# A change to a kernel

A Trainium2 kernel in raw Bass. Each change is traced through the code before it is run; then its result is given, and at the end why.

## The inputs

From the reference program:

~~~python
kernel_name = 'mk_seq_postln_d1_jaxref_r4_957358'
_drawn_inputs = setup_inputs
def setup_inputs(seed: int=0):
    np.random.seed(seed)
    _w = jnp.asarray
    def _L0_attn_setup():
        import jax, jax.numpy as jnp
        import numpy as np
        N_HEAD = 16
        def _rope_cos_sin(T, D):
            half = D // 2
            i = jnp.arange(half, dtype=jnp.float32)
            alpha = 1.0 / 10000.0 ** (2.0 * i / D)
            ang = jnp.arange(T, dtype=jnp.float32)[:, None] * alpha
            return (jnp.cos(ang), jnp.sin(ang))
        def _apply_rope(t, cos, sin):
            half = t.shape[-1] // 2
            xr, xi = (t[..., :half], t[..., half:])
            return jnp.concatenate([xr * cos - xi * sin, xr * sin + xi * cos], axis=-1)
        key = jax.random.key(seed)
        ks = jax.random.split(key, 5)
        B, T, C = (4, 512, 256)
        s = 0.02
        x = jax.random.normal(ks[0], (B, T, C), jnp.float32)
        wq = jax.random.normal(ks[1], (C, C), jnp.float32) * s
        wk = jax.random.normal(ks[2], (C, C), jnp.float32) * s
        wv = jax.random.normal(ks[3], (C, C), jnp.float32) * s
        wp = jax.random.normal(ks[4], (C, C), jnp.float32) * s
        zb = jnp.zeros((C,), jnp.float32)
        return {'x': x, 'wq': wq, 'bq': zb, 'wk': wk, 'bk': zb, 'wv': wv, 'bv': zb, 'wp': wp, 'bp': zb}
    _L0_attn_in = _L0_attn_setup()
    def _L0_ffn_setup():
        import jax, jax.numpy as jnp
        import numpy as np
        TOP_K = 8
        NUM_EXPERTS = 32
        HIDDEN = 256
        EXPERT_DIM = 128
        key = jax.random.key(seed)
        k1, k2, k3, k4 = jax.random.split(key, 4)
        hidden_states = jax.random.normal(k1, (1, 512, HIDDEN), dtype=jnp.float32)
        gate_w = jax.random.normal(k2, (NUM_EXPERTS, HIDDEN), dtype=jnp.float32) * 0.02
        gate_up_w = jax.random.normal(k3, (NUM_EXPERTS, 2 * EXPERT_DIM, HIDDEN), dtype=jnp.float32) * 0.02
        down_w = jax.random.normal(k4, (NUM_EXPERTS, HIDDEN, EXPERT_DIM), dtype=jnp.float32) * 0.02
        return {'hidden_states': hidden_states, 'gate_w': gate_w, 'gate_up_w': gate_up_w, 'down_w': down_w}
    _L0_ffn_in = _L0_ffn_setup()
    _d = {'L0_attn_x': _L0_attn_in['x'], 'L0_attn_wq': _L0_attn_in['wq'], 'L0_attn_bq': _L0_attn_in['bq'], 'L0_attn_wk': _L0_attn_in['wk'], 'L0_attn_bk': _L0_attn_in['bk'], 'L0_attn_wv': _L0_attn_in['wv'], 'L0_attn_bv': _L0_attn_in['bv'], 'L0_attn_wp': _L0_attn_in['wp'], 'L0_attn_bp': _L0_attn_in['bp'], 'L0_ffn_gate_w': _L0_ffn_in['gate_w'], 'L0_ffn_gate_up_w': _L0_ffn_in['gate_up_w'], 'L0_ffn_down_w': _L0_ffn_in['down_w']}
    _x0 = _d['L0_attn_x']
    _d['L0_attn_x'] = jax.random.normal(jax.random.fold_in(jax.random.key(seed), 1), (16, 512, 256), dtype=_x0.dtype)
    del _x0
    return _d
def setup_inputs(seed=0):
    import zlib
    import numpy as np
    out = dict(_drawn_inputs(seed))
    spreads = {'L0_attn_bq': (0.0, 0.8),
     'L0_attn_bk': (0.0, 0.8),
     'L0_attn_bv': (0.0, 0.1),
     'L0_attn_bp': (0.0, 0.1)}
    factors = {'L0_attn_wq': 8.0,
     'L0_attn_wk': 8.0,
     'L0_attn_wv': 4.666,
     'L0_ffn_gate_w': 8.0,
     'L0_ffn_gate_up_w': 8.0,
     'L0_ffn_down_w': 8.0}
    for name, (base, spread) in spreads.items():
        noise = np.random.default_rng([zlib.crc32(name.encode()), seed]).standard_normal(out[name].shape)
        drawn = base * np.exp(spread * noise) if base else spread * noise
        out[name] = jnp.asarray(drawn.astype(out[name].dtype))
    for name, factor in factors.items():
        out[name] = (out[name] * factor).astype(out[name].dtype)
    return out
~~~

## The kernel

This version passes the check below. Parts that the changes do not touch are left out, as marked.

~~~python
from contextlib import ExitStack
import numpy as np
import concourse.bass as bass
import concourse.mybir as mybir
F32 = mybir.dt.float32
BF16 = mybir.dt.bfloat16
F16 = mybir.dt.float16
I32 = mybir.dt.int32
ALU = mybir.AluOpType
ACT = mybir.ActivationFunctionType
AX = mybir.AxisListType
P = 128
B, T, C = 16, 512, 256
H, D = 16, 16
E, F, TOPK = 32, 128, 8
NT = T // P
NC = C // P
NQ = H // 4
HALF = D // 2
EPS = 1e-5
# ... lines 21 to 23 left out
DV = D + 1
# ... lines 25 to 40 left out
SLOT_NORM = (20, 21, 22)
SLOT_X1 = (24, 25)
SLOT_SPLIT = 26
# ... lines 44 to 51 stand in the diff
LE = STEPS // NQ
PLACES = [(4, 0), (4, 2), (5, 0), (5, 2), (6, 0), (6, 2), (7, 0), (7, 2), (0, 0), (0, 2), (1, 0)]
MSLOT = {at: m for m, at in enumerate(PLACES)}
MHALF = 4
# ... lines 56 to 62 stand in the diff
NDUMMY = 32
NROW = [E * rs + NDUMMY * BLK for rs in RS]
MB = GMAX * T // BLK
NSLOT = [((hi - lo) * T * TOPK // BLK + E) // 2 for lo, hi in GROUPS]
SLOT0 = [sum(NSLOT[:g]) for g in range(NG + 1)]
# ... lines 68 to 94 stand in the diff
def table_of(i):
    return [g for g, (lo, hi) in enumerate(GROUPS) if hi == i]
# ... lines 97 to 103 stand in the diff
def prep_step(i, e):
    if e % LE != PREP_K:
# ... lines 106 to 110 left out
def odd_plan():
    bank, at = {}, [0]
# ... lines 113 to 118 left out
        for half in range(2):
# ... lines 120 to 125 left out
    for m, (k, place) in enumerate(PLACES):
        if k >= MHALF:
            take(0, "max", 1, m)
    for i in range(B + 2):
        for e in range(STEPS):
# ... lines 131 to 158 left out
            if prep_step(i, e):
# ... lines 160 to 163 left out
                if stage == 1 and p in (2, 3):
                    take(i, "fin", p - 2)
    return bank
ODD_BANK = odd_plan()
# ... lines 168 to 180 stand in the diff
        def sem(name):
            return ctx.enter_context(nc.semaphore(name))
        gu_hi = sb("gu_hi", [P, E, NC, 2, F], F16)
# ... lines 184 to 198 left out
        identh = sb("identh", [P, P], F16)
        maskq = sb("maskq", [P, P], BF16)
        maskk = sb("maskk", [P, P], BF16)
        before = sb("before", [P, P], BF16)
# ... lines 203 to 205 left out
        tcol, st2 = [tiny[:, 0:6], tiny[:, 40:46]], tiny[:, 6:12]
        mv2, ve2, rs2 = tiny[:, 12:16].rearrange("p (r k) -> p r k", r=2), tiny[:, 16:18], tiny[:, 18:20]
        sm, ve, rs, rinv, rc = tiny[:, 20:24], tiny[:, 24:28], tiny[:, 28:32], tiny[:, 32:34], tiny[:, 34:36]
        nb = tiny[:, 36:40]
        rcb = sb("rcb", [P, C])
        mhalf = sb("mhalf", [P, NT])
# ... lines 212 to 214 left out
        qs = sb("qs", [P, 3, 4, T], BF16)
        ks = sb("ks", [P, 3, 4, T], BF16)
        vx = sb("vx", [P, 2 * VW])
        pT = [sb("pT0", [P, 4, T]), sb("pT1", [P, 4, T - P])]
        work = sb("work", [P, 3 * T])
        xin = sb("xin", [P, NT, C])
        xTden = sb("xTden", [P, NC, T])
        ynum = sb("ynum", [P, NC, T])
        den = sb("den", [P, H * T // P])
        qf = sb("qf", [P, 2, T])
        pbuf = sb("pbuf", [P, 2, 3, T], BF16)
        yev = sb("yev", [P, T])
# ... lines 227 to 230 left out
        x1 = sb("x1", [P, NT, C])
        x1T = sb("x1T", [P, NC, T])
        eq = x1T[:, :, :].rearrange("p a t -> p (a t)")
# ... lines 234 to 241 left out
        le = lg
        val = lg2
# ... lines 244 to 257 stand in the diff
        mgu = prep[:, 3 * C + E:3 * C + 3 * E].rearrange("p (e m) -> p e m", e=E)
        mx2 = prep[:, 3 * C + 3 * E:3 * C + 3 * E + 4].rearrange("p (r m) -> p r m", r=2)
# ... lines 260 to 273 stand in the diff
        s_cst = sem("s_cst")
        s_wnat = sem("s_wnat")
        s_row = [sem("s_row0"), sem("s_row1")]
        s_drow = [sem("s_drow0"), sem("s_drow1")]
        s_set = sem("s_set")
# ... lines 279 to 291 left out
        s_st = sem("s_st"); s_exp = sem("s_exp"); s_pv = sem("s_pv"); s_yv = sem("s_yv")
        s_yw = sem("s_yw"); s_yd = sem("s_yd"); s_dn = sem("s_dn"); s_rw = sem("s_rw")
        s_xr = sem("s_xr"); s_yn = sem("s_yn"); s_yr = sem("s_yr"); s_prj = sem("s_prj")
        s_ln1 = sem("s_ln1"); s_rs1 = sem("s_rs1"); s_nb = sem("s_nb"); s_bmm = sem("s_bmm"); s_bias = sem("s_bias"); s_x1 = sem("s_x1"); s_x1s = sem("s_x1s")
        s_x1t = sem("s_x1t"); s_x1T = sem("s_x1T"); s_gt = sem("s_gt"); s_ve = sem("s_ve")
        s_rt = sem("s_rt"); s_le = sem("s_le"); s_rank = sem("s_rank"); s_val = sem("s_val"); s_idx = sem("s_idx"); s_w8 = sem("s_w8")
        s_scat = sem("s_scat"); s_tail = sem("s_tail")
        s_tcomp = sem("s_tcomp"); s_ttr = sem("s_ttr"); s_tab = sem("s_tab")
        s_hi = sem("s_hi"); s_lo = sem("s_lo")
        s_xs = [sem(f"s_xs{k}") for k in range(NXR)]
# ... lines 302 to 316 stand in the diff
                eng.wait_ge(s, value)
        def has(i, lo, hi):
            return lo <= i <= hi
# ... lines 320 to 332 left out
        def along(v, n):
            return v.rearrange("p (m o) -> p m o", o=1).to_broadcast([P, v.shape[1], n])
# ... lines 335 to 339 left out
        class Table:
            def __init__(self, eng, row, top):
                self.eng, self.row, self.top = eng, row, top
                self.regs = [eng.alloc_register(f"block_{row}_{k}") for k in range(NREG)]
# ... lines 344 to 351 stand in the diff
                self.eng.load(self.regs[0:count], tab[self.row:self.row + 1, n:n + count])
                for k in range(count):
                    self.values[n + k] = self.eng.snap(self.regs[k], min_val=0, max_val=self.top[g])
            def __call__(self, n):
                if n not in self.values:
                    self.load(n)
                return self.values[n]
        block = ctx.enter_context(nc.Block())
        @block.sync
        def _(sp):
            for dst, src in ((ident[:, :], ident_h), (cosT[:, :], cos_t), (sinT[:, :], sin_t)):
                sp.dma_start(dst, src).then_inc(s_cst, 16)
            for dst, src in ((bqc, bq), (bkc, bk)):
                for r in range(2):
                    sp.dma_start(dst[:, r:r + 1], src.rearrange("(h r j o) -> r h j o", h=H, r=2, o=1)[r]).then_inc(s_cst, 16)
            for kc in range(NC):
                sp.dma_start(bvc[:, kc:kc + 1], bv.rearrange("(n p o) -> n p o", p=P, o=1)[kc]).then_inc(s_cst, 16)
            sp.dma_start(bias[:, :], bp.rearrange("(o c) -> o c", o=1).to_broadcast([P, C])).then_inc(s_cst, 16)
# ... lines 370 to 375 stand in the diff
                                 src.rearrange("(h r j) c -> r h j c", h=H, r=2)[r]).then_inc(s_wnat, 16)
# ... lines 377 to 379 left out
            for e in range(2):
# ... lines 381 to 387 stand in the diff
                    wait(sp, s_qkw, 192 * (b + 1))
                wait(sp, s_st, 16 * (m - 2))
                for n, dst in enumerate((qs, ks)):
# ... lines 391 to 407 left out
            def reciprocals_in(b):
# ... lines 409 to 412 left out
                for c in range(NC):
                    src = rec_dram[b][8 * c:8 * c + 8, :].rearrange("h (o t) -> h o t", o=1).to_broadcast([8, D, T])
# ... lines 415 to 420 left out
            def write_parts(b, n):
                runs = (((0, 3, 0), (3, 2, 0), (5, 1, 0)), ((0, 3, 0), (3, 2, 1), (5, 1, 2)))[n]
                wait(sp, s_pp, 2 * b + n + 1)
                dst = parts_dram[b, n].rearrange("(p r a) t -> r p a t", r=2, a=6)
                for half in range(2):
                    for at, count, part in runs:
                        src = pbuf[:, half, part:part + count, :] if n == 0 else \
# ... lines 428 to 434 stand in the diff
                    wait(sp, s_tab, g + 1)
                if e % NREG == 0:
# ... lines 437 to 443 stand in the diff
                g = GROUP_OF[n // 2]
                if n == 2 * SLOT0[g]:
                    wait(sp, s_scat, 512 * GROUPS[g][1])
# ... lines 447 to 471 stand in the diff
                if e == SLOT_DEN:
# ... lines 473 to 489 left out
            for i in range(NB):
                nxt = has(i, 0, NB - 2)
                for e in range(STEPS):
# ... lines 493 to 499 left out
                            write_parts(i + 1, n)
# ... lines 501 to 506 stand in the diff
                i, e = NB + k // STEPS, k % STEPS
# ... lines 508 to 532 stand in the diff
                wait(pool, s_p1t, 2 * b)
                pool.dma_start(xin[:, :, :], x[b].rearrange("(n p) c -> p n c", p=P)).then_inc(s_xin, 16)
            def rsqrt(b):
                wait(pool, s_ln1, LN * b + LN)
                nc.gpsimd.tensor_scalar(ve[:, :], mv[:, :, 1], 1.0, EPS, ALU.mult, ALU.add).then_inc(s_ve, 1)
                wait(pool, s_ve, b + 1)
                nc.gpsimd.tensor_tensor(rs[:, :], ve[:, :], mhalf[:, :], ALU.pow).then_inc(s_rs1, 1)
            def store_x1(b):
                wait(pool, s_x1, NT * (b + 1))
                pool.dma_start(x1_dram[b].rearrange("(n p) c -> p n c", p=P), x1[:, :, :]).then_inc(s_x1s, 16)
# ... lines 543 to 594 stand in the diff
            class Odd:
# ... lines 596 to 748 left out
            expert = Table(pe, 0, [E - 1] * NG)
            def block_turn(n):
# ... lines 751 to 753 left out
                wait(pe, s_xs[r], 16 * (n // NXR + 1))
                if n < 2:
                    wait(pe, *odd.last[k])
                wait(pe, s_xe, n - 1)
                o = ps[:, k, :].bitcast(F16)
# ... lines 759 to 765 stand in the diff
                k = bank[s % 2]
# ... lines 767 to 769 left out
                    pe.wait_ge(s_slo, E)
# ... lines 771 to 777 stand in the diff
                        return w[:, bass.ds(e, 1), kc, m, :].rearrange("p o f -> p (o f)")
                    last = hilo(ps[:, k, a * BLK:(a + 1) * BLK],
# ... lines 780 to 782 left out
            def down(s, a):
# ... lines 784 to 786 left out
                if n == 0:
                    wait(pe, s_yv, NQ * NB)
                elif n == 2 * TWO_Y:
# ... lines 790 to 796 stand in the diff
                    h_hi, h_lo = (h[:, r, a * BLK + m * P:a * BLK + (m + 1) * P] for h in (hh, hl))
# ... lines 798 to 875 left out
        def _(act):
            def actv(o, i, f, **k):
                return nc.scalar.activation(o, i, f, **k)
# ... lines 879 to 952 left out
            def exp(i, g, k, a):
# ... lines 954 to 957 left out
                actv(pT[s % 2][:, h, 0:n], ps[:, BANK_ST + h, 0:n], ACT.Exp,
                     scale=float(1.0 / np.sqrt(np.float32(D)))).then_inc(s_exp, 1)
# ... lines 960 to 970 left out
            expert = Table(act, 0, [E - 1] * NG)
            def block_copy(n):
                if n >= 2 * S:
                    return
# ... lines 975 to 982 stand in the diff
                for a in range(2):
                    actv(hf[:, s % 2, a * BLK:(a + 1) * BLK], ps[:, BANK_G[s % 2], a * BLK:(a + 1) * BLK], ACT.Tanh,
                         scale=mgh[:, bass.ds(expert(2 * s + a), 1)]).then_inc(s_th, 1)
            def upper(s):
                wait(act, s_t2, s + 1)
                wait(act, s_d, 2 * (s - 1))
                actv(hh[:, s % 2, :], hf[:, s % 2, :], ACT.Copy).then_inc(s_hh, 1)
            def rows_copy(n):
# ... lines 991 to 998 stand in the diff
            part_copy(0, 0, 1)
# ... lines 1000 to 1059 left out
        def _(dve):
# ... lines 1061 to 1064 left out
            V.tensor_copy(maskq[:, :], x1[:, 0, 0:P]).then_inc(s_set, 1)
            V.tensor_copy(maskk[:, :], x1[:, 1, 0:P]).then_inc(s_set, 1)
            V.tensor_scalar(before[:, :], x1[:, 0, 0:P], 0.0, None, ALU.is_lt).then_inc(s_set, 1)
            V.memset(ones[:, :], 1.0).then_inc(s_set, 1)
# ... lines 1069 to 1074 stand in the diff
            for kc in range(NC):
                V.tensor_copy(x1[:, 2 + kc, 0:P], bvc[:, kc:kc + 1].to_broadcast([P, P])).then_inc(s_set, 1)
            dve.wait_ge(s_set, N_SET)
# ... lines 1078 to 1105 left out
                    V.tensor_reduce(rinv[:, :], ps[:, odd_bank("fin", 0), 0:C].rearrange("p (m f) -> p m f", m=NC), axis=AX.X,
                                    op=ALU.max).then_inc(s_mid, 1)
# ... lines 1108 to 1202 left out
            def router_weights(b):
                n = [WT * b]
                def step(ins):
                    n[0] += 1
                    ins.then_inc(s_w8, 1)
                    wait(dve, s_w8, n[0])
                wait(dve, s_le, b + 1)
# ... lines 1210 to 1228 stand in the diff
                    n[0] += 1
                    ins.then_inc(s_tcomp, 1)
                    wait(dve, s_tcomp, n[0])
# ... lines 1232 to 1241 left out
                elif part == 1:
                    for k in range(5):
                        src, dst = cum[k % 2], cum[1 - k % 2]
# ... lines 1245 to 1289 left out
            def times_up(s):
                wait(dve, s_u, s + 1)
                wait(dve, s_t1, s + 1)
                V.scalar_tensor_tensor(out=hf[:, s % 2, :], in0=hf[:, s % 2, :], scalar=0.125, in1=ps[:, BANK_U[s % 2], :],
                                       op0=ALU.mult, op1=ALU.mult).then_inc(s_t2, 1)
            def lower(s):
# ... lines 1296 to 1341 stand in the diff
            def divide(b, c):
                wait(dve, s_yd, 64 * (b + 1))
                V.tensor_tensor(ynum[:, c, :], ynum[:, c, :], xTden[:, c, :], ALU.mult).then_inc(s_yn, 1)
# ... lines 1345 to 1378 left out
            def end_of_batch(i, e):
# ... lines 1380 to 1392 left out
                    router_mask(i - 1)
# ... lines 1394 to 1401 stand in the diff
            for i in range(NB):
                for e in range(STEPS):
# ... lines 1404 to 1419 left out
                    if e > 0 and prep_step(i, e - 1):
# ... lines 1421 to 1440 stand in the diff
                if i <= NB + 1:
# ... lines 1442 to 1448 stand in the diff
    ang = np.arange(T, dtype=np.float32)[:, None] * alpha
    rows = np.tile(ang.T, (H, 1))
    cos_t, sin_t = np.cos(rows).astype(np.float32), np.sin(rows).astype(np.float32)
    r = np.arange(P)
# ... lines 1453 to 1462 stand in the diff
    import concourse.bacc as _bacc
    from concourse.bass_utils import run_bass_kernel_spmd as _run
# ... lines 1465 to 1472 left out
~~~

## The check

Each version is built for the chip and then run in the instruction-level simulator with its race detector on. The run must end, and the outputs must be finite and agree with the reference within bounds. A version can fail by a data race, a semaphore race, a deadlock, NaN or inf, wrong values, a read of memory that it has not written, or a refusal by the build. The simulator fills memory that was never written with NaN and refuses most reads of bytes that still belong to an earlier tile.

## Change 1, to the kernel above

~~~diff
--- before.py
+++ after.py
@@ -44,8 +44,7 @@
 SLOT_ROUTER = 26
 SLOT_RANK = 28
 SLOT_WEIGHTS = 29
-SLOT_MATCH = (10, 11, 18)
-SLOT_TABLE = 19
+SLOT_TABLE = 10
 SLOT_TABLE_OUT = 25
 SLOT_TAILS = 27
 STEPS = 32
@@ -56,7 +55,7 @@
 SPLIT, TURN, ROWS_K = (1, 2), (2, 2), 3
 PREP_K = 2
 BLK = 256
-GROUPS = ((0, 8), (8, 13), (13, 16))
+GROUPS = ((0, 12), (12, 16))
 NG = len(GROUPS)
 GMAX = max(hi - lo for lo, hi in GROUPS)
 RS = [(hi - lo) * T + BLK for lo, hi in GROUPS]
@@ -68,27 +67,33 @@
 S = SLOT0[-1]
 LAG = 2
 TWO_Y = 2 * STEPS
-COMBINE = ((SLOT0[1] + 4, SLOT0[2] + 2), (SLOT0[2] + 4, SLOT0[3] + 2), (SLOT0[3] + 4, SLOT0[3] + 16))
-NK = COMBINE[-1][1]
-NXR = 4
-NYG = 12
+RW = 2 * C + 2 * E + 16
+NJ = 4
+TILES = [(SLOT0[g + 1] + 5, SLOT0[g + 2] + 3) for g in range(NG - 1)] + [(S + 6, S + 10)]
+NK = TILES[-1][1]
+ADD_LAG = LAG + 1
+NXR = 14
+NXT = 4
+NYR = 6
 NACC = 4
 NREG = 8
 RT = 11
 VT = 7
-WT = 7
+WT = 4
 TPARTS = [-(-2 * n // P) for n in NSLOT]
 TB = [0]
 for parts in TPARTS:
     TB.append(TB[-1] + 13 + 9 * parts)
 def plan():
-    units_at = {}
-    for (lo, hi), (first, last) in zip(GROUPS, COMBINE):
-        units = list(range(lo * NT * TOPK, hi * NT * TOPK))
-        for k, n in enumerate(units):
-            units_at.setdefault(first + k * (last - first) // len(units), []).append(n)
-    return units_at
-UNITS_AT = plan()
+    tiles_at = {}
+    for (lo, hi), (first, last) in zip(GROUPS, TILES):
+        tiles = list(range(lo * NT, hi * NT))
+        for k, q in enumerate(tiles):
+            tiles_at.setdefault(first + k * (last - first) // len(tiles), []).append(q)
+    return tiles_at
+TILES_AT = plan()
+RA = [(hi - lo) * T + BLK for lo, hi in GROUPS]
+FILLS = [(g, j, n) for g in range(NG) for j in range(NJ) for n in range(RA[g] // (2 * P))]
 GROUP_OF = [g for g in range(NG) for _ in range(NSLOT[g])]
 def batch_group(b):
     return [g for g, (lo, hi) in enumerate(GROUPS) if lo <= b < hi][0]
@@ -97,7 +102,7 @@
 def y_bank(n):
     return (6, 7)[n % 2] if n // 2 >= TWO_Y else 7
 def y_on_vector(n):
-    return n % 2 == 1 and n // 2 + LAG < COMBINE[0][0]
+    return n % 2 == 1 and n // 2 + LAG < TILES[0][0]
 def max_group(i, e):
     n = NQ * i + e // LE + (2 if e % LE >= MHALF else 1)
     return n if n < NQ * B else None
@@ -168,13 +173,13 @@
 def odd_bank(*job):
     return ODD_BANK[job]
 def build(nc, x, wq, bq, wk, bk, wv, bv, wp, bp, gate_w, gate_up_w, down_w,
-          cos_t, sin_t, ident_h, mask_h, route_h, zeros_h, out, NB=B):
+          cos_t, sin_t, ident_h, mask_h, route_h, zeros_h, ids_h, out, NB=B):
     parts_dram = nc.dram_tensor("qk_parts", [B, 2, H * KS, T], BF16, kind="Internal").ap()
     att_dram = nc.dram_tensor("attention", [B, H, 2, D, T], F32, kind="Internal").ap()
     x1_dram = nc.dram_tensor("x1_scratch", [B, T, C], F32, kind="Internal").ap()
     rec_dram = nc.dram_tensor("reciprocals", [B, H, T], F32, kind="Internal").ap()
-    xsort = [nc.dram_tensor(f"x_sorted{k}", [NROW[k], 2 * C], F16, kind="Internal").ap() for k in range(NG)]
-    ysort = [nc.dram_tensor(f"y_sorted{k}", [NROW[k], C], I32, kind="Internal").ap() for k in range(NG)]
+    xsort = [nc.dram_tensor(f"x_sorted{k}", [NROW[k], RW], F16, kind="Internal").ap() for k in range(NG)]
+    yacc = [[nc.dram_tensor(f"y_sum{k}_{j}", [RA[k], C], F32, kind="Internal").ap() for j in range(NJ)] for k in range(NG)]
     with ExitStack() as ctx:
         def sb(name, shape, dt=F32):
             return ctx.enter_context(nc.sbuf_tensor(name, shape, dt))
@@ -244,14 +249,18 @@
         pos8 = v8
         base = sb("base", [P, E])
         idx = sb("idx", [P, B, NT * TOPK], I32)
-        w8 = sb("w8", [P, B, NT * TOPK])
+        ids = sb("ids", [P, B * NT], I32)
+        zero = sb("zero", [P, 2 * C])
         cum = [eq[:, at:at + 16 + E] for at in (E * MB, E * MB + 16 + E)]
         nbk = eq[:, E * MB + 2 * (16 + E):E * MB + 2 * (16 + E) + E]
         cnt = lg2[:, 0, :]
         ind = lg2[:, 1, :]
         tab = sb("tab", [3, 2 * S], I32)
         ztab = sb("ztab", [1, NG, E], I32)
-        xhl = sb("xhl", [P, NT, 2 * C], F16)
+        xhl = sb("xhl", [P, NT, RW], F16)
+        xhl_words = xhl[:, :, :].rearrange("p t c -> p (t c)")
+        xhl_w = xhl_words.bitcast(F32).rearrange("p (t c) -> p t c", t=NT)[:, :, C:C + E]
+        xhl_id = xhl_words.bitcast(I32).rearrange("p (t c) -> p t c", t=NT)[:, :, C + E]
         prep = sb("prep", [P, 3 * C + 3 * E + 8])
         mxd, rinvb, rwide = (prep[:, k * C:(k + 1) * C] for k in range(3))
         mm = prep[:, 3 * C:3 * C + E]
@@ -260,14 +269,26 @@
         rcp = prep[:, 3 * C + 3 * E + 4:3 * C + 3 * E + 8].rearrange("p (r m) -> p r m", r=2)
         wv_nat, wp_nat = (pT[0][:, k, :].rearrange("p (m c) -> p m c", m=2) for k in range(2))
         gate_nat = pT[1][0:E, 0, 0:C]
-        xnat = qs[:, 0:2, :, :].rearrange("p r h t -> p (r h t)").bitcast(F16).rearrange("p (r m c) -> p r m c", r=NXR, m=2)
-        acc = qs[:, 2, :, :].rearrange("p h t -> p (h t)").bitcast(F32).rearrange("p (r c) -> p r c", r=NACC)
-        yg = ks[:, :, :, :].rearrange("p r h t -> p (r h t)").bitcast(F32).rearrange("p (r c) -> p r c", r=NYG)
-        xT = pT[0][:, :, :].rearrange("p h t -> p (h t)").bitcast(F16).rearrange("p (r k t) -> p r k t", r=NXR, k=2 * NC)
+        row_homes = [(qs[:, :, :, :].rearrange("p r h t -> p (r h t)"), 5), (ks[:, :, :, :].rearrange("p r h t -> p (r h t)"), 5),
+                     (pT[1][:, :, :].rearrange("p h t -> p (h t)"), 2), (pbuf[:, :, :, :].rearrange("p r a t -> p (r a t)"), 2)]
+        def row_views(dt, width):
+            return [home.bitcast(dt)[:, k * 2 * width:(k + 1) * 2 * width].rearrange("p (m c) -> p m c", m=2)
+                    for home, count in row_homes for k in range(count)]
+        xnat = row_views(F16, RW)
+        xw = [v[:, :, C:C + E] for v in row_views(F32, RW // 2)]
+        xid = [v[:, :, C + E:C + E + 1] for v in row_views(I32, RW // 2)]
+        xT = pT[0][:, :, :].rearrange("p h t -> p (h t)").bitcast(F16).rearrange("p (r k t) -> p r k t", r=NXT, k=2 * NC)
         hf = vx[:, 0:2 * T].rearrange("p (r t) -> p r t", r=2)
         hh = vx[:, 2 * T:3 * T].bitcast(F16).rearrange("p (r t) -> p r t", r=2)
         hl = vx[:, 3 * T:4 * T].bitcast(F16).rearrange("p (r t) -> p r t", r=2)
-        ysb = work[:, 0:4 * C].rearrange("p (r m c) -> p r m c", r=2, m=2)
+        ysb = [home[:, k * 2 * C:(k + 1) * 2 * C].rearrange("p (m c) -> p m c", m=2)
+               for home, count in ((work, 3), (xin[:, :, :].rearrange("p n c -> p (n c)"), 2), (yev, 1)) for k in range(count)]
+        acc = [home.rearrange("p a b -> p (a b)").rearrange("p (j c) -> p j c", j=NJ)
+               for home in (xTden[:, :, :], ynum[:, :, :], qf[:, :, :], x1[:, :, :])]
+        fin = [home[:, k * C:(k + 1) * C] for home in (x1T[:, :, :].rearrange("p a t -> p (a t)"), xhl_words.bitcast(F32))
+               for k in range(NT)]
+        lmv = prep[:, 2 * C:2 * C + 4 * NT].rearrange("p (r k) -> p r k", r=2 * NT)
+        lve, lrs = (prep[:, 2 * C + (4 + 2 * k) * NT:2 * C + (6 + 2 * k) * NT] for k in range(2))
         x1r = prep[:, 0:2 * C].rearrange("p (r c) -> p r c", r=2)
         ps = ctx.enter_context(nc.psum_tensor("ps", [P, 8, 512], F32))
         BANK_G, BANK_U, BANK_ST, BANK_PV, BANK_X = (0, 1), (2, 3), 0, 7, (4, 5)
@@ -302,15 +323,16 @@
         s_xt = sem("s_xt"); s_xe = sem("s_xe")
         s_g = sem("s_g"); s_u = sem("s_u"); s_d = sem("s_d")
         s_th = sem("s_th"); s_t1 = sem("s_t1"); s_t2 = sem("s_t2"); s_hh = sem("s_hh"); s_h = sem("s_h")
-        s_yc = [sem("s_yc0"), sem("s_yc1")]
-        s_ys = [sem("s_ys0"), sem("s_ys1")]
-        s_yg = [sem(f"s_yg{k}") for k in range(NYG)]
+        s_yc = [sem(f"s_yc{k}") for k in range(NYR)]
+        s_zero = sem("s_zero"); s_id = sem("s_id")
+        s_add = [sem(f"s_add{k}") for k in range(NJ)]
+        s_ac = [sem(f"s_ac{k}") for k in range(NACC)]
         s_x1r = [sem("s_x1r0"), sem("s_x1r1")]
-        s_use = sem("s_use"); s_cmb = sem("s_cmb"); s_ve2 = sem("s_ve2"); s_rs2 = sem("s_rs2"); s_nrm = sem("s_nrm")
-        s_os = [sem(f"s_os{k}") for k in range(NACC)]
-        N_CST = 16 * (3 + 4 + 3 + 2 + 1)
+        s_cmb = sem("s_cmb"); s_ve2 = sem("s_ve2"); s_rs2 = sem("s_rs2"); s_nrm = sem("s_nrm")
+        s_os = [sem(f"s_os{k}") for k in range(2 * NT)]
+        N_CST = 16 * (3 + 4 + 3 + 2 + 1 + 1)
         N_WNAT = 16 * (4 + 3)
-        N_SET = 14
+        N_SET = 15
         LN = 10
         def wait(eng, s, value):
             if value > 0:
@@ -344,8 +366,8 @@
                 self.values = {}
             def load(self, n):
                 g = GROUP_OF[n // 2]
+                n -= (n - 2 * SLOT0[g]) % NREG
                 j = n - 2 * SLOT0[g]
-                assert j % NREG == 0
                 count = min(NREG, 2 * NSLOT[g] - j)
                 if j == 0:
                     wait(self.eng, s_tab, g + 1)
@@ -370,6 +392,7 @@
             sp.dma_start(x1[:, 0, 0:P], mask_h[0]).then_inc(s_cst, 16)
             sp.dma_start(x1[:, 1, 0:P], mask_h[1]).then_inc(s_cst, 16)
             sp.dma_start(route[:, :], route_h).then_inc(s_cst, 16)
+            sp.dma_start(ids[:, :], ids_h).then_inc(s_cst, 16)
             for n, src in enumerate((wq, wk)):
                 for r in range(2):
                     sp.dma_start(x1T[:, n, r * C:(r + 1) * C],
@@ -381,7 +404,7 @@
                 load_rows(sp, e)
             for g in range(NG):
                 sp.dma_start(xsort[g][E * RS[g]:E * RS[g] + BLK, :].rearrange("(a b) c -> a (b c)", a=16),
-                             zeros_h.rearrange("(a b) c -> a (b c)", a=16)).then_inc(s_tail, 16)
+                             zeros_h[g].rearrange("(a b) c -> a (b c)", a=16)).then_inc(s_tail, 16)
             def load_stack(m):
                 b, g, r = m // NQ, m % NQ, m % 3
                 if g == 0:
@@ -428,7 +451,6 @@
                             pbuf[:, half, part:part + 1, :].to_broadcast([P, count, T])
                         sp.dma_start(dst[half][:, at:at + count, :], src).then_inc(s_qkw, 16)
             x_row = Table(sp, 1, [E * rs for rs in RS])
-            y_row = Table(sp, 2, [n - BLK for n in NROW])
             tail_regs = [sp.alloc_register(f"tail_{k}") for k in range(NREG)]
             def clear_tail(g, e):
                 if e == 0:
@@ -437,7 +459,13 @@
                     sp.load(tail_regs, ztab[0:1, g, e:e + NREG])
                 row = sp.snap(tail_regs[e % NREG], min_val=0, max_val=NROW[g] - BLK)
                 sp.dma_start(xsort[g][bass.ds(row, BLK), :].rearrange("(a b) c -> a (b c)", a=16),
-                             zeros_h.rearrange("(a b) c -> a (b c)", a=16)).then_inc(s_tail, 16)
+                             zeros_h[g].rearrange("(a b) c -> a (b c)", a=16)).then_inc(s_tail, 16)
+            def zero_sums(n):
+                g, j, part = FILLS[n]
+                if n == 0:
+                    wait(sp, s_set, N_SET)
+                dst = yacc[g][j][2 * P * part:2 * P * (part + 1), :].rearrange("(p a) c -> p (a c)", a=2)
+                sp.dma_start(dst, zero[:, :]).then_inc(s_zero, 16)
             def block_in(n):
                 if n >= 2 * S:
                     return
@@ -447,25 +475,34 @@
                     wait(sp, s_tail, 16 * (NG + E * (g + 1)))
                 if n == 0:
                     wait(sp, s_st, 64 * NB)
-                wait(sp, s_xt, n - NXR + 1)
+                if n == 10:
+                    wait(sp, s_pv, 4 * NQ * NB)
+                if n >= NXR:
+                    wait(sp, s_add[(n - NXR) % NJ], 32 * ((n - NXR) // NJ + 1))
                 src = xsort[g][bass.ds(x_row(n), BLK), :].rearrange("(p m) c -> p m c", m=2)
-                sp.dma_start(xnat[:, n % NXR, :, :], src).then_inc(s_xs[n % NXR], 16)
-            def block_out(n):
-                wait(sp, s_yc[n % 2], n // 2 + 1)
-                dst = ysort[GROUP_OF[n // 2]][bass.ds(y_row(n), BLK), :].rearrange("(p m) c -> p m c", m=2)
-                sp.dma_start(dst, ysb[:, n % 2, :, :].bitcast(I32)).then_inc(s_ys[n % 2], 16)
+                sp.dma_start(xnat[n % NXR], src).then_inc(s_xs[n % NXR], 16)
             def sum_rows(q):
-                b, t = q // NT, q % NT
+                b, t, r = q // NT, q % NT, q % NACC
+                g = batch_group(b)
                 if q == 0:
                     wait(sp, s_x1s, 16 * NB)
+                    wait(sp, s_x1t, 2 * NB)
+                    wait(sp, s_lo, NB)
+                    wait(sp, s_prj, 2 * NB)
                     wait(sp, s_rcb, 1)
                     wait(sp, s_dlo, E // 2)
-                wait(sp, s_cmb, 4 * (q - 2) + 2)
+                if q == GROUPS[g][0] * NT:
+                    for j in range(NJ):
+                        wait(sp, s_add[j], 32 * (2 * SLOT0[g + 1] // NJ))
+                wait(sp, s_cmb, 5 * (q - 2) + 3)
                 sp.dma_start(x1r[:, q % 2, :], x1_dram[b, t * P:(t + 1) * P, :]).then_inc(s_x1r[q % 2], 16)
+                at = (b - GROUPS[g][0]) * T + t * P
+                for j in range(NJ):
+                    sp.dma_start(acc[r][:, j, :], yacc[g][j][at:at + P, :]).then_inc(s_ac[r], 16)
             def rows_out(q):
                 b, t = q // NT, q % NT
                 wait(sp, s_nrm, q + 1)
-                sp.dma_start(out[b, t * P:(t + 1) * P, :], acc[:, q % NACC, :]).then_inc(s_os[q % NACC], 16)
+                sp.dma_start(out[b, t * P:(t + 1) * P, :], fin[q % (2 * NT)]).then_inc(s_os[q % (2 * NT)], 16)
             def end_of_batch(i, e):
                 if e == 0:
                     residual_rows(i - 1)
@@ -501,6 +538,9 @@
                     if i > 0:
                         end_of_batch(i, e)
                     tails(i, e)
+                    fill, third = divmod(i * STEPS + e - 12, 3)
+                    if third == 0 and 0 <= fill < len(FILLS):
+                        zero_sums(fill)
             for n in range(6):
                 block_in(n)
             for k in range(NK):
@@ -508,25 +548,22 @@
                 if i == NB:
                     end_of_batch(i, e)
                 tails(i, e)
-                for a in range(2):
-                    if k < S:
+                if k < S:
+                    for a in range(2):
                         block_in(2 * k + 6 + a)
-                    if 0 <= k - LAG < S:
-                        block_out(2 * (k - LAG) + a)
-                for n in UNITS_AT.get(k - 1, ()):
-                    q, c = n // TOPK, n % TOPK
-                    if c == TOPK - 1 and q > 0:
-                        rows_out(q - 1)
-                for n in UNITS_AT.get(k, ()):
-                    q, c = n // TOPK, n % TOPK
-                    if n == 0:
-                        sum_rows(0)
-                    if c == 0 and q + 1 < B * NT:
+                for q in TILES_AT.get(k, ()):
+                    g = batch_group(q // NT)
+                    if q == GROUPS[g][0] * NT:
+                        sum_rows(q)
                         sum_rows(q + 1)
-            rows_out(B * NT - 2)
-            rows_out(B * NT - 1)
-            for r in range(NACC):
-                sp.wait_ge(s_os[r], 16 * B * NT // NACC)
+                    if q > NT:
+                        rows_out(q - NT - 1)
+                    if q + 2 < GROUPS[g][1] * NT:
+                        sum_rows(q + 2)
+            for q in range((B - 1) * NT - 1, B * NT):
+                rows_out(q)
+            for r in range(2 * NT):
+                sp.wait_ge(s_os[r], 16 * B * NT // (2 * NT))
         @block.gpsimd
         def _(pool):
             def load_x(b):
@@ -543,52 +580,58 @@
             def scatter(b, t):
                 g = batch_group(b)
                 if t == 0:
+                    wait(pool, s_scat, 512 * b)
+                    nc.gpsimd.tensor_copy(xhl_id, ids[:, b * NT:(b + 1) * NT]).then_inc(s_id, 1)
+                    wait(pool, s_id, b + 1)
                     wait(pool, s_idx, b + 1)
                     wait(pool, s_lo, b + 1)
+                    wait(pool, s_w8, WT * (b + 1))
                 for k in range(TOPK):
                     at = idx[:, b, t * TOPK + k:t * TOPK + k + 1]
                     pool.indirect_dma_start(xsort[g][:, :], bass.IndirectOffsetOnAxis(ap=at, axis=0),
                                             xhl[:, t, :], None).then_inc(s_scat, 16)
-            def gather(n):
-                b, t, k = n // (NT * TOPK), n // TOPK % NT, n % TOPK
-                g = batch_group(b)
+            def add_rows(n):
+                r, j = n % NYR, n % NJ
                 if n == 0:
-                    wait(pool, s_st, 64 * NB)
-                if n == GROUPS[g][0] * NT * TOPK:
-                    for r in range(2):
-                        wait(pool, s_ys[r], 16 * SLOT0[g + 1])
-                wait(pool, s_use, n - NYG + 1)
-                at = idx[:, b, t * TOPK + k:t * TOPK + k + 1]
-                pool.indirect_dma_start(yg[:, n % NYG, :].bitcast(I32), None, ysort[g][:, :],
-                                        bass.IndirectOffsetOnAxis(ap=at, axis=0)).then_inc(s_yg[n % NYG], 16)
-            def last_rsqrt(q):
-                r = q % 2
-                wait(pool, s_cmb, 4 * q + 4)
-                nc.gpsimd.tensor_scalar(ve2[:, r:r + 1], mv2[:, r, 1:2], 1.0, EPS, ALU.mult, ALU.add).then_inc(s_ve2, 1)
-                wait(pool, s_ve2, q + 1)
-                nc.gpsimd.tensor_tensor(rs2[:, r:r + 1], ve2[:, r:r + 1], mhalf[:, 0:1], ALU.pow).then_inc(s_rs2, 1)
+                    wait(pool, s_zero, 16 * len(FILLS))
+                wait(pool, s_yc[r], 2 * (n // NYR + 1))
+                wait(pool, s_add[j], 32 * (n // NJ))
+                for m in range(2):
+                    pool.indirect_dma_start(yacc[GROUP_OF[n // 2]][j][:, :], bass.IndirectOffsetOnAxis(ap=xid[n % NXR][:, m, :], axis=0),
+                                            ysb[r][:, m, :], None, compute_op=ALU.add).then_inc(s_add[j], 16)
+            def last_rsqrt(b):
+                half = b % 2
+                wait(pool, s_ve2, b + 1)
+                wait(pool, s_nrm, NT * (b - 1))
+                nc.gpsimd.tensor_tensor(lrs[:, half * NT:(half + 1) * NT], lve[:, half * NT:(half + 1) * NT], mhalf[:, :],
+                                        ALU.pow).then_inc(s_rs2, 1)
             load_x(0)
             load_x(1)
             pool.wait_ge(s_set, N_SET)
-            for i in range(NB + 2):
+            def routing(i, e):
+                if e == 0 and has(i, 2, NB + 1):
+                    scatter(i - 2, 1)
+                if e == 2 and i + 2 < NB:
+                    load_x(i + 2)
+                if e in (5, 10) and has(i, 2, NB + 1):
+                    scatter(i - 2, (5, 10).index(e) + 2)
+                if e == SLOT_NORM[0] and has(i, 1, NB):
+                    rsqrt(i - 1)
+                if e == SLOT_NORM[2] and has(i, 1, NB):
+                    store_x1(i - 1)
+                if e == 29 and has(i, 1, NB):
+                    scatter(i - 1, 0)
+            for i in range(NB):
                 for e in range(STEPS):
-                    if e == 0 and i >= 2:
-                        scatter(i - 2, 1)
-                    if e == 2 and i + 2 < NB:
-                        load_x(i + 2)
-                    if e in (5, 10) and i >= 2:
-                        scatter(i - 2, (5, 10).index(e) + 2)
-                    if e == SLOT_NORM[0] and has(i, 1, NB):
-                        rsqrt(i - 1)
-                    if e == SLOT_NORM[2] and has(i, 1, NB):
-                        store_x1(i - 1)
-                    if e == 29 and has(i, 1, NB):
-                        scatter(i - 1, 0)
-            for n in range(B * NT * TOPK):
-                gather(n)
-                if n % TOPK == 6 and n >= 2 * TOPK - 2:
-                    last_rsqrt(n // TOPK - 1)
-            last_rsqrt(B * NT - 1)
+                    routing(i, e)
+            for k in range(NK + 2):
+                routing(NB + k // STEPS, k % STEPS)
+                if ADD_LAG <= k < S + ADD_LAG:
+                    for a in range(2):
+                        add_rows(2 * (k - ADD_LAG) + a)
+                for q in TILES_AT.get(k - 2, ()):
+                    if q % NT == NT - 1:
+                        last_rsqrt(q // NT)
         @block.tensor
         def _(pe):
             mmul = nc.tensor.matmul
@@ -759,7 +802,7 @@
                 for c in range(2 * NC):
                     for m in range(2):
                         last = nc.tensor.transpose(o[:, c * BLK + m * P:c * BLK + (m + 1) * P],
-                                                   xnat[:, r, m, c * P:(c + 1) * P], identh[:, :])
+                                                   xnat[r][:, m, c * P:(c + 1) * P], identh[:, :])
                 last.then_inc(s_xt, 1)
             def gate_or_up(s, m):
                 bank, used, done = ((BANK_G, s_t1, s_g), (BANK_U, s_t2, s_u))[m]
@@ -771,7 +814,7 @@
                 wait(pe, used, s - 1)
                 for a in range(2):
                     n = 2 * s + a
-                    e, r = expert(n), n % NXR
+                    e, r = expert(n), n % NXT
                     if m == 0:
                         wait(pe, s_xe, n + 1)
                     def weights(w, kc):
@@ -790,7 +833,7 @@
                     wait(pe, *odd.last[k])
                 else:
                     last_in_bank = n - 1 if s < TWO_Y else n - 2
-                    wait(pe, s_yc[last_in_bank % 2], last_in_bank // 2 + 1)
+                    wait(pe, s_yc[last_in_bank % NYR], 2 * (last_in_bank // NYR + 1))
                 d_hi, d_lo = (dn[:, bass.ds(e, 1), p, :].rearrange("p o c -> p (o c)") for p in range(2))
                 for m in range(2):
                     o = ps[:, k, m * C:(m + 1) * C]
@@ -975,8 +1018,8 @@
                 if n == 0:
                     wait(act, s_pv, 4 * NQ * NB)
                 wait(act, s_xt, n + 1)
-                wait(act, s_u, (n - NXR) // 2 + 1)
-                actv(xT[:, n % NXR, :, :].rearrange("p k t -> p (k t)"), ps[:, BANK_X[n % 2], :].bitcast(F16), ACT.Copy).then_inc(s_xe, 1)
+                wait(act, s_u, (n - NXT) // 2 + 1)
+                actv(xT[:, n % NXT, :, :].rearrange("p k t -> p (k t)"), ps[:, BANK_X[n % 2], :].bitcast(F16), ACT.Copy).then_inc(s_xe, 1)
             def tanh(s):
                 wait(act, s_g, s + 1)
                 wait(act, s_h, s - 1)
@@ -991,8 +1034,13 @@
                 if y_on_vector(n):
                     return
                 wait(act, s_d, n + 1)
-                wait(act, s_ys[n % 2], 16 * (n // 2))
-                actv(ysb[:, n % 2, :, :].rearrange("p m c -> p (m c)"), ps[:, y_bank(n), :], ACT.Copy).then_inc(s_yc[n % 2], 1)
+                if n < NYR:
+                    wait(act, s_yw, 64 * NB)
+                else:
+                    wait(act, s_add[(n - NYR) % NJ], 32 * ((n - NYR) // NJ + 1))
+                for m in range(2):
+                    actv(ysb[n % NYR][:, m, :], ps[:, y_bank(n), m * C:(m + 1) * C], ACT.Copy,
+                         scale=xw[n % NXR][:, m, bass.ds(expert(n), 1)]).then_inc(s_yc[n % NYR], 1)
             for kc in range(NC):
                 x_out(0, kc)
             part_copy(0, 0, 0)
@@ -1069,6 +1117,7 @@
             V.memset(ks[KS:KX, :, :, :], 1.0).then_inc(s_set, 1)
             V.memset(vx[:, :], 1.0).then_inc(s_set, 1)
             V.memset(mhalf[:, :], -0.5).then_inc(s_set, 1)
+            V.memset(zero[:, :], 0.0).then_inc(s_set, 1)
             V.memset(mk[:, 0:NT, :], 0.0).then_inc(s_set, 1)
             V.memset(mk[:, 2 * NT, :], 0.0).then_inc(s_set, 1)
             V.tensor_copy(base[:, :], base0[0]).then_inc(s_set, 1)
@@ -1210,19 +1259,8 @@
                 step(V.tensor_tensor(le[:, :, :], le[:, :, :], msk, ALU.mult))
                 step(V.tensor_reduce(sm[:, :], le[:, :, :], axis=AX.X, op=ALU.add))
                 step(V.reciprocal(sm[:, :], sm[:, :]))
-                step(V.tensor_tensor(le[:, :, :], le[:, :, :], along(sm[:, :], E), ALU.mult))
-            def router_match(b, part):
-                def each_k(v):
-                    return v.rearrange("p t (o e) -> p t o e", o=1).to_broadcast([P, NT, TOPK, E])
-                here = eq.rearrange("p (t k e) -> p t k e", t=NT, k=TOPK)
-                place = pos8[:, :, :].rearrange("p t (k o) -> p t k o", o=1).to_broadcast([P, NT, TOPK, E])
-                wait(dve, s_w8, WT * b + 4 + part)
-                if part == 0:
-                    V.tensor_tensor(here, each_k(val[:, :, :]), place, ALU.is_equal).then_inc(s_w8, 1)
-                elif part == 1:
-                    V.tensor_tensor(here, here, each_k(le[:, :, :]), ALU.mult).then_inc(s_w8, 1)
-                else:
-                    V.tensor_reduce(w8[:, b, :], eq.rearrange("p (k e) -> p k e", e=E), axis=AX.X, op=ALU.add).then_inc(s_w8, 1)
+                wait(dve, s_scat, 512 * b)
+                step(V.tensor_tensor(xhl_w, le[:, :, :], along(sm[:, :], E), ALU.mult))
             def block_table(g, part):
                 n = [TB[g] + (0, 6, 11, 20)[part] if part < 4 else TB[g + 1]]
                 def step(ins):
@@ -1296,46 +1334,44 @@
                 wait(dve, s_hh, s + 1)
                 wait(dve, s_d, 2 * (s - 1))
                 V.tensor_tensor(hl[:, s % 2, :], hf[:, s % 2, :], hh[:, s % 2, :], ALU.subtract).then_inc(s_h, 1)
+            expert = Table(dve, 0, [E - 1] * NG)
             def rows_copy(n):
                 if not y_on_vector(n):
                     return
                 wait(dve, s_d, n + 1)
-                wait(dve, s_ys[n % 2], 16 * (n // 2))
-                V.tensor_copy(ysb[:, n % 2, :, :].rearrange("p m c -> p (m c)"), ps[:, y_bank(n), :]).then_inc(s_yc[n % 2], 1)
-            def combine(n):
-                q, k, b = n // TOPK, n % TOPK, n // (NT * TOPK)
-                a = acc[:, q % NACC, :]
-                w = w8[:, b, n % (NT * TOPK):n % (NT * TOPK) + 1]
-                if n == 0:
-                    wait(dve, s_st, 64 * NB)
-                    wait(dve, s_w8, WT * NB)
-                wait(dve, s_yg[n % NYG], 16 * (n // NYG + 1))
-                if k == 0:
-                    wait(dve, s_os[q % NACC], 16 * (q // NACC))
-                    V.tensor_scalar(a, yg[:, n % NYG, :], w, None, ALU.mult).then_inc(s_use, 1)
+                if n < NYR:
+                    wait(dve, s_yw, 64 * NB)
                 else:
-                    wait(dve, s_use, n)
-                    V.scalar_tensor_tensor(out=a, in0=yg[:, n % NYG, :], scalar=w, in1=a,
-                                           op0=ALU.mult, op1=ALU.add).then_inc(s_use, 1)
-                if k == TOPK - 1:
-                    last_stats(q)
-                    if q > 0:
-                        last_norm(q - 1)
-            def last_stats(q):
-                a, at = acc[:, q % NACC, :], 4 * q
-                wait(dve, s_use, TOPK * (q + 1))
+                    wait(dve, s_add[(n - NYR) % NJ], 32 * ((n - NYR) // NJ + 1))
+                for m in range(2):
+                    V.tensor_scalar(ysb[n % NYR][:, m, :], ps[:, y_bank(n), m * C:(m + 1) * C],
+                                    xw[n % NXR][:, m, bass.ds(expert(n), 1)], None, ALU.mult).then_inc(s_yc[n % NYR], 1)
+            def total(q):
+                a, at, r = fin[q % (2 * NT)], 5 * q, q % 2
+                if q == 0:
+                    wait(dve, s_scat, 512 * NB)
+                wait(dve, s_ac[q % NACC], 16 * NJ * (q // NACC + 1))
+                wait(dve, s_os[q % (2 * NT)], 16 * (q // (2 * NT)))
+                V.tensor_reduce(a, acc[q % NACC].rearrange("p j c -> p c j"), axis=AX.X, op=ALU.add).then_inc(s_cmb, 1)
+                wait(dve, s_cmb, at + 1)
                 V.tensor_tensor(a, a, rcb[:, :], ALU.mult).then_inc(s_cmb, 1)
-                wait(dve, s_cmb, at + 1)
-                wait(dve, s_x1r[q % 2], 16 * (q // 2 + 1))
-                V.tensor_tensor(a, a, x1r[:, q % 2, :], ALU.add).then_inc(s_cmb, 1)
                 wait(dve, s_cmb, at + 2)
+                wait(dve, s_x1r[r], 16 * (q // 2 + 1))
+                V.tensor_tensor(a, a, x1r[:, r, :], ALU.add).then_inc(s_cmb, 1)
+                wait(dve, s_cmb, at + 3)
                 V.bn_stats(st2, a).then_inc(s_cmb, 1)
-                wait(dve, s_cmb, at + 3)
-                V.bn_aggr(mv2[:, q % 2, :], st2).then_inc(s_cmb, 1)
+                wait(dve, s_cmb, at + 4)
+                V.bn_aggr(lmv[:, q % (2 * NT), :], st2).then_inc(s_cmb, 1)
+                if q % NT == NT - 1:
+                    at, half = 5 * q + 5, q // NT % 2
+                    wait(dve, s_cmb, at)
+                    wait(dve, s_rs2, q // NT)
+                    V.tensor_scalar(lve[:, half * NT:(half + 1) * NT], lmv[:, half * NT:(half + 1) * NT, 1], EPS, None,
+                                    ALU.add).then_inc(s_ve2, 1)
             def last_norm(q):
-                a, r = acc[:, q % NACC, :], q % 2
-                wait(dve, s_rs2, q + 1)
-                V.tensor_scalar(a, a, mv2[:, r, 0:1], rs2[:, r:r + 1], ALU.subtract, ALU.mult).then_inc(s_nrm, 1)
+                a, r = fin[q % (2 * NT)], q % (2 * NT)
+                wait(dve, s_rs2, q // NT + 1)
+                V.tensor_scalar(a, a, lmv[:, r, 0:1], lrs[:, r:r + 1], ALU.subtract, ALU.mult).then_inc(s_nrm, 1)
             def reciprocals(b):
                 wait(dve, s_dn, 16 * (b + 1))
                 V.reciprocal(den[:, :], den[:, :]).then_inc(s_yr, 1)
@@ -1394,8 +1430,6 @@
                 if e == SLOT_WEIGHTS:
                     router_weights(i - 1)
             def end_of_routing(i, e):
-                if e in SLOT_MATCH:
-                    router_match(i - 2, SLOT_MATCH.index(e))
                 if 0 <= e - SLOT_TABLE < 4:
                     for t in table_of(i - 1):
                         block_table(t, e - SLOT_TABLE)
@@ -1421,20 +1455,18 @@
                         prepare(*prep_step(i, e - 1))
             for k in range(NK):
                 i, e = NB + k // STEPS, k % STEPS
-                units = UNITS_AT.get(k, [])
-                half = len(units) // 2
                 odd_job(i, e, 0)
                 if 1 <= k <= S:
                     lower(k - 1)
-                for n in units[:half]:
-                    combine(n)
                 if k < S:
                     gated(k)
                 odd_job(i, e, 1)
-                for n in units[half:]:
-                    combine(n)
                 if k < S:
                     times_up(k)
+                for q in TILES_AT.get(k, ()):
+                    total(q)
+                    if q >= NT:
+                        last_norm(q - NT)
                 odd_job(i, e, 2)
                 if i == NB:
                     end_of_batch(i, e)
@@ -1442,7 +1474,8 @@
                     end_of_routing(i, e)
                 if 0 <= k - LAG < S:
                     rows_copy(2 * (k - LAG) + 1)
-            last_norm(B * NT - 1)
+            for q in range((B - 1) * NT, B * NT):
+                last_norm(q)
 def tables():
     i = np.arange(HALF, dtype=np.float32)
     alpha = (np.float32(1.0) / np.power(np.float32(10000.0), np.float32(2.0) * i / np.float32(D))).astype(np.float32)
@@ -1453,10 +1486,15 @@
     above = np.where(r[None, :] > r[:, None], np.float32(NEG), np.float32(0))
     route = np.concatenate([r[:, None], r[:, None] + P] + [np.tile(np.arange(E) * rs + 1, (P, 1)) for rs in RS] +
                            [np.tile(np.arange(MB) * BLK, (P, 1))], 1)
+    zeros = np.zeros((NG, BLK, RW), np.float16)
+    for g, (lo, hi) in enumerate(GROUPS):
+        zeros.view(np.int32)[g, :, C + E] = (hi - lo) * T + np.arange(BLK)
+    first = np.array([GROUPS[batch_group(b)][0] for b in range(B)])
+    ids = ((np.arange(B) - first)[None, :, None] * T + np.arange(NT)[None, None, :] * P + r[:, None, None]).reshape(P, B * NT)
     return {"cos_t": cos_t, "sin_t": sin_t, "ident_h": np.eye(P, dtype=np.float32),
             "mask_h": np.ascontiguousarray(np.stack([above, above.T])),
             "route_h": np.ascontiguousarray(route.astype(np.float32)),
-            "zeros_h": np.zeros((BLK, 2 * C), np.float16)}
+            "zeros_h": zeros, "ids_h": np.ascontiguousarray(ids.astype(np.int32))}
 _INS = ["L0_attn_x", "L0_attn_wq", "L0_attn_bq", "L0_attn_wk", "L0_attn_bk", "L0_attn_wv", "L0_attn_bv",
         "L0_attn_wp", "L0_attn_bp", "L0_ffn_gate_w", "L0_ffn_gate_up_w", "L0_ffn_down_w"]
 def kernel(**inputs):
~~~

### Trace

1. Hunks in order.
- Constants: `SLOT_MATCH` removed, `SLOT_TABLE = 10`, `GROUPS = ((0, 12), (12, 16))`, `RW = 592`, `NJ = 4`, `TILES`, `NXR = 14`, `NXT = 4`, `NYR = 6`, `WT = 4`, `RA`, `FILLS`.
- DRAM: `xsort` rows widen to `RW`; `ysort` becomes `yacc[g][j]`.
- SBUF: `w8` removed; `ids`, `zero` added; `xhl` widened, with views `xhl_w`, `xhl_id`. `xnat`, `xw`, `xid`, `ysb`, `acc`, `fin`, `lmv`, `lve`, `lrs` are aliases.
- Semaphores: `s_yc[6]`, `s_zero`, `s_id`, `s_add[4]`, `s_ac[4]`, `s_os[8]`; `N_CST` +16, `N_SET` 15.
- `Table.load` rounds `n` down.
- SP: `ids` load, `zero_sums`, new waits in `block_in` and `sum_rows`; `block_out` removed.
- Pool: id copy in `scatter`, `add_rows`, `last_rsqrt` per batch, merged loop.
- PE, ACT: `NXT`/`NYR` indices; `rows_copy` scaled by `xw`.
- DVE: `zero` memset, weights into `xhl_w`, `total`, `last_norm`.
- Host: `zeros`, `ids`.

2. Numbers. `NSLOT` = (192+32)//2 = 112 and (64+32)//2 = 48, so `SLOT0` = [0,112,160] and S = 160. `TILES` = [(117,163),(166,170)], NK = 170. `RA` = [6400, 2304]. `FILLS` = 4·25 + 4·9 = 136; the last fill needs `i*32+e` = 12+405 = 417 < 512, so all are issued. `TPARTS` = [2,1].

3. Do the views fit? One slot is 2·592·2 = 2368 B. `qs`, `ks`: 5 slots = 11840 of 12288 B. `pT[1]`: 4736 of 6144 B. `pbuf`: 4736 of 6144 B. `ysb`: 3·512 = 1536 words of `work`, 2·512 of `xin`, 512 of `yev`. `fin[4..7]` take 1024 of the 1184 words of `xhl`. `lmv` is 512..528, `lve` 528..536, `lrs` 536..544 of `prep`. Row stride 1184 B keeps word alignment. SBUF grows by at most 2048+256+640−2048 B, which is small. `eq` must hold `E*MB` + 128 = 896 of 1024 words.

4. Setup counts. One more DMA on `s_cst` and one more memset on `s_set` match `N_CST` and `N_SET`. Pool reads `ids` after `s_set` ≥ 15; the DVE's `s_cst` wait is in left-out lines.

5. Who writes all 592 halves of an `xhl` row? Halves 0..511 come from the hi/lo split. Words 256..287 (halves 512..575) come from `V.tensor_tensor(xhl_w, ...)`. Word 288 (halves 576, 577) comes from `tensor_copy(xhl_id, ...)`. Words 289..295 (halves 578..591) have no writer before the scatters among the changed lines: the only memset added is `zero`, and `N_SET` rises by exactly one. `xhl` is its own `sb` tensor, and the old code had no such columns. `scatter(0, 0)` reads `xhl[:, t, :]` whole, so it reads 14 never-written halves per row. The simulator fills them with NaN; they go to `xsort` and return into `xnat`. The transposes read `c*P:(c+1)*P` for c < 4, `xw` reads `C:C+E`, `xid` reads word 288. No compute instruction reads the NaN in the pad, so the NaN does not reach an output. The read itself is certain, at i = 1, e = 29. A related pattern: fp32 weights and int ids pass through F16-typed DMA operands and can hold NaN bit patterns in their low halves.

6. Other readers of unwritten bytes. Unused blocks read the dummy block at `E*RS[g]`, filled from `zeros_h[g]`, ids 6144..6399 < `RA`. Tails are cleared likewise. Within one `add_rows` DMA, ids are distinct tokens or distinct dummy rows `2p+m`. A tail block mixes real rows and dummy rows, still unique.

7. `xhl` ordering. `xhl_w` of batch b waits `s_scat` ≥ 512·b. DVE runs `router_weights(b)` at i = b+1, e = 29; the last scatter of b−1 is at i = b+1, e = 10, so the wait can be met. `scatter(b, 0)` waits `s_w8` ≥ 4(b+1): four `step` calls per batch, matching `WT = 4`. The removed `router_match` wrote `eq`; `block_table` now uses it at e = 10..13, after the scatters' `idx` was formed.

8. `s_add`. Each block gives 32 to `s_add[n%4]`, and `wait(pool, s_add[j], 32 * (n // NJ))` holds the next block of that j until all earlier adds landed. Every wait is on a multiple of 32, with at most two DMAs of one block in flight, so values are unambiguous. The two halves m = 0, 1 hit different rows. `sum_rows` waits 32·(224/4) = 1792 and 32·80 = 2560; both are reached. `s_zero` ≥ 2176 precedes add 0.

9. Slot reuse. `block_in(n)` waits for add n−14, which followed `rows_copy(n-14)`, `down`, and the turn; the slot is free. Homes: `qs`/`ks` by `s_st`, `pT[1]` at n = 10 by `s_pv`. `pbuf` at n = 12 has no own wait, but `s_st` ≥ 64·NB follows the stack loads, which wait `s_qkw`. `ysb` first use waits `s_yw`; `work` and `xin` depend on left-out lines. Timing: `block_in(2k+6)` needs add 2k−8, issued by Pool at step k−1. No cycle.

10. Pool's merged loop. `add_rows(0)` at k = 3 needs `s_yc`, hence `block_in(0)`, which needs `s_scat` ≥ 6144, long met. Group 1 needs 8192, reached at k = 42. `scatter(15,0)` at k = 29 needs DVE at k = 29, whose `rows_copy` waits on adds Pool issued earlier. `down(0)` waits `s_yv`, unchanged.

11. `acc` and `fin`. `sum_rows(q)` waits `s_cmb` ≥ 5(q−2)+3, covering the reduce of q−4 and the `x1r` add of q−2. `s_ac[r]` gets 64 per tile, with the next load of that r gated. `rows_out(q-5)` issued at tile q needs `last_norm(q-5)`, issued after `total(q-1)`. `total(q)` needs `rows_out(q-8)`, issued at tile q−3. `last_norm(q-4)` needs `last_rsqrt`, at Pool step k+2, which follows adds for s = k−1. The DVE stalls in step k+1 after `times_up(k+1)` and `lower(k)`; `y_on_vector` is false there, so ACT copies need `down(k-1)`, needing `lower(k-1)`, done. `last_rsqrt` closes. `bn_aggr` writes `lmv[:, r, :]`, four wide, where `mv2` was two wide; this mismatch may be refused by the builder, which the Trainium skill does not say.

12. New operands. ACT Copy takes `scale=xw[...][:, m, bass.ds(...)]`, a register-addressed pointer as Tanh already shows in form; the skill notes special operand handling for Copy without detail. The DVE gains a `Table`; ACT calls `expert(n)` behind `tanh(s+2)`: at a multiple of 8 the rounded `load` is not repeated because `values` caches old snaps, while `regs` were reloaded. Whether `snap` copies the register decides this; PE's `down` already lags the same way, and ACT's lag is at most four blocks. Unsettled by printed lines.

13. Correction to step 11: `lmv` has `4 * NT` = 16 words with r = 8, so k = 2. It matches `mv2`; no mismatch.

14. Weighing. The certain fault is step 5: the first scatter reads pad halves nobody wrote. It may be reported as an unwritten read, or as NaN on the way, or pass as inert copied bytes. Races through many aliases, and indirect accumulates over whole `yacc` tensors, are possible later. The unwritten pad comes first on every schedule, so the forecast is a failure there.

Verdict before the run: it reads memory that it has not written, or goes out of bounds (chance of passing: 30 in 100).

### Result

The version read memory that it had not written, or went out of bounds.

~~~text
RuntimeError: Attempt to read data for sbuf tensor xhl (id: 63) accessed memory that's partially uninitialized
~~~

## Trying a fix

Step 5 found this. The message's `xhl` is the tile whose rows `scatter` reads whole; `RW = 2 * C + 2 * E + 16` gives 592 halves, while data, weights and id fill 578. Trimming `RW` removes the unwritten 14 without adding a writer to order.

~~~diff
--- before.py
+++ after.py
@@ -68,5 +68,5 @@
 LAG = 2
 TWO_Y = 2 * STEPS
-RW = 2 * C + 2 * E + 16
+RW = 2 * C + 2 * E + 2
 NJ = 4
 TILES = [(SLOT0[g + 1] + 5, SLOT0[g + 2] + 3) for g in range(NG - 1)] + [(S + 6, S + 10)]
~~~

Words 0..288 of each row then all have writers, and word 288 still holds the id. `RW` stays even, so every fp32 view stays aligned; a slot shrinks to 2312 bytes, and `fin` needs 1024 of the 1156 words in `xhl`. No semaphore count moves. The risk is a second fault hidden by the early stop: a race through the aliases, two accumulating DMAs in flight on one `yacc` tensor, or register-addressed scales. Chance of passing: 45 in 100.

The patched version produced NaN or inf.

~~~text
NonfiniteError: xhl has 32 nan elements, 0.043252595155709346%
~~~

### A second try, on top of the first

The first cause was right and its patch held: no unwritten read is reported, and a fault that it hid now shows. The message counts 32 NaN in `xhl`; 0.04325 percent makes that 32 of 73984 = 128 * 578, one `xhl[:, t, :]` in F16. `V.tensor_tensor(xhl_w, ...)`, which the change added, stores fp32 weights there. Each token has 8 nonzero ones, 1024 in all, and a random low half has all five fp16 exponent bits set once in 32: about 32. Step 5 noted the pattern. The rows need an integer type on every DMA: the `scatter`, the loads of `block_in`, and so `xsort` and the zero rows, lest a type difference ask for a cast. Compute keeps its F16, F32 and I32 views. Mending `scatter` alone would leave the same read in `block_in`.

~~~diff
--- before.py
+++ after.py
@@ -179,5 +179,5 @@
     x1_dram = nc.dram_tensor("x1_scratch", [B, T, C], F32, kind="Internal").ap()
     rec_dram = nc.dram_tensor("reciprocals", [B, H, T], F32, kind="Internal").ap()
-    xsort = [nc.dram_tensor(f"x_sorted{k}", [NROW[k], RW], F16, kind="Internal").ap() for k in range(NG)]
+    xsort = [nc.dram_tensor(f"x_sorted{k}", [NROW[k], RW // 2], I32, kind="Internal").ap() for k in range(NG)]
     yacc = [[nc.dram_tensor(f"y_sum{k}_{j}", [RA[k], C], F32, kind="Internal").ap() for j in range(NJ)] for k in range(NG)]
     with ExitStack() as ctx:
@@ -260,4 +260,5 @@
         xhl = sb("xhl", [P, NT, RW], F16)
         xhl_words = xhl[:, :, :].rearrange("p t c -> p (t c)")
+        xhl_rows = xhl_words.bitcast(I32).rearrange("p (t c) -> p t c", t=NT)
         xhl_w = xhl_words.bitcast(F32).rearrange("p (t c) -> p t c", t=NT)[:, :, C:C + E]
         xhl_id = xhl_words.bitcast(I32).rearrange("p (t c) -> p t c", t=NT)[:, :, C + E]
@@ -276,4 +277,5 @@
                     for home, count in row_homes for k in range(count)]
         xnat = row_views(F16, RW)
+        xnat_rows = row_views(I32, RW // 2)
         xw = [v[:, :, C:C + E] for v in row_views(F32, RW // 2)]
         xid = [v[:, :, C + E:C + E + 1] for v in row_views(I32, RW // 2)]
@@ -481,5 +483,5 @@
                     wait(sp, s_add[(n - NXR) % NJ], 32 * ((n - NXR) // NJ + 1))
                 src = xsort[g][bass.ds(x_row(n), BLK), :].rearrange("(p m) c -> p m c", m=2)
-                sp.dma_start(xnat[n % NXR], src).then_inc(s_xs[n % NXR], 16)
+                sp.dma_start(xnat_rows[n % NXR], src).then_inc(s_xs[n % NXR], 16)
             def sum_rows(q):
                 b, t, r = q // NT, q % NT, q % NACC
@@ -590,5 +592,5 @@
                     at = idx[:, b, t * TOPK + k:t * TOPK + k + 1]
                     pool.indirect_dma_start(xsort[g][:, :], bass.IndirectOffsetOnAxis(ap=at, axis=0),
-                                            xhl[:, t, :], None).then_inc(s_scat, 16)
+                                            xhl_rows[:, t, :], None).then_inc(s_scat, 16)
             def add_rows(n):
                 r, j = n % NYR, n % NJ
@@ -1495,5 +1497,5 @@
             "mask_h": np.ascontiguousarray(np.stack([above, above.T])),
             "route_h": np.ascontiguousarray(route.astype(np.float32)),
-            "zeros_h": zeros, "ids_h": np.ascontiguousarray(ids.astype(np.int32))}
+            "zeros_h": zeros.view(np.int32), "ids_h": np.ascontiguousarray(ids.astype(np.int32))}
 _INS = ["L0_attn_x", "L0_attn_wq", "L0_attn_bq", "L0_attn_wk", "L0_attn_bk", "L0_attn_wv", "L0_attn_bv",
         "L0_attn_wp", "L0_attn_bp", "L0_ffn_gate_w", "L0_ffn_gate_up_w", "L0_ffn_down_w"]
~~~

Both ends of each row DMA become I32 of 289 words, so the same bytes move and none is judged as a float; the compute views read only the part in their own type. No count or space changes. Left-out lines likely take the input's type from the host array, as `ids_h` suggests. Beyond the first scatter, the accumulating DMAs, the register-addressed scales and the aliases have not yet been run, which keeps the chance moderate. Chance of passing: 57 in 100.

The patched version passed the check.

The run confirms that `xhl` rows of 578 halves moved as I32 pass, and that the host array's type was guessed rightly; nothing was run on a chip. Trimming `RW` cures the unwritten read. The retyping moves the same bytes and only quiets the check. It gives nothing up. "need an integer type" is too strict: F32 rows would show no NaN either, since finite fp16 pairs never fill an fp32 exponent. That form was not run.

## Why change 1 failed

The first rule comes from the first message: a DMA's read of an SBUF tensor whose range is partly unwritten is refused, whether or not the values are later used. Before the change the rows were `2 * C` halves wide, with no pad.

On a chip the stale pad would reach no result: the transposes, `xw` and `xid` read only words 0..288.

The second message gives another rule: a DMA's source is tested for NaN in the type its operand declares. An F16 view over fp32 words judges each low half as a number of its own. Before the change a row held only fp16 data, so the declared type was the true one.

Here both ends had one type, so the DMA was a plain copy, and the weights are read back through an F32 view. On a chip the F16 rows would therefore carry the same bytes to the same readers. The check objects to the label, not to a lost value (F16 rows were not run on a chip).

The trace in hindsight. Step 5 decided both faults. Its sum of written halves was settled by the first message. Its related concern, NaN bit patterns in F16 operands, was settled by the second for the weights. For the ids it is false: every id is below 6400, and an fp16 NaN needs a half above 31744. Step 14 did not carry that concern into its list of later faults.

Step 5's "they go to `xsort` and return" is false in the first run, which stops at the read. Step 14's "pass as inert copied bytes" did not happen.

Step 10's "long met" holds. 6144 = 512·12 needs `scatter(11, 3)`, which Pool issues at i = 13, e = 10, before the merged loop begins.

Step 11's "four wide" is false: 16 words / 8 = 2, as step 13 corrected.

Steps 4, 9 and 12 rested on left-out lines or on unknown `snap` behaviour. The patched version passed with those lines as they are, so the check found no fault there.

To carry over. When a change widens a row that a DMA reads whole, add up the columns covered by each writer and compare the sum with the new width. Padding columns need a writer ordered before the first read, or have to go, or every read must leave them out. When a row mixes types, ask what its words look like in the type that the DMA declares.
